# PSUM banks pooled into one four-bank evacuation tensor, engine steps reordered, and first and last bodies split into halves in a raw-semaphore attention kernel

A Trainium2 kernel in raw Bass, reviewed for correctness before it was run.

## The reference

~~~python
import numpy as np
import jax
import jax.numpy as jnp
def _softmax(x, axis=-1):
    return jax.nn.softmax(x, axis=axis)
def _gelu(x):
    return jax.nn.gelu(x, approximate=True)
def _silu(x):
    return jax.nn.silu(x)
def _sigmoid(x):
    return jax.nn.sigmoid(x)
def _layernorm(x, axis=-1, eps=1e-05):
    m = jnp.mean(x, axis=axis, keepdims=True)
    v = jnp.var(x, axis=axis, keepdims=True)
    return (x - m) / jnp.sqrt(v + eps)
def _scatter_add(tgt, idx, src, axis=0):
    return tgt.at[idx].add(src)
def _segment_sum(src, seg, n):
    return jax.ops.segment_sum(src, seg, n)
kernel_name = 'mk_rec_standalone_d1_rec_r8_585824'
def setup_inputs(seed: int=0):
    np.random.seed(seed)
    _w = jnp.asarray
    def _rec_inputs():
        import jax
        import jax.numpy as jnp
        _rk = jax.random.key(seed)
        r_x = -0.000154596 + 0.999967 * jax.random.normal(jax.random.fold_in(_rk, 1), (2048, 64, 128), jnp.float32)
        return r_x
    r_x = _rec_inputs()
    def _L0_rec_setup():
        import jax, jax.numpy as jnp
        import numpy as np
        B, F, E = (2048, 64, 128)
        ATT_D, HEADS = (32, 4)
        def _split_heads(t):
            b, f, _ = t.shape
            return t.reshape(b, f, HEADS, ATT_D).transpose(2, 0, 1, 3)
        key = jax.random.key(seed)
        k0, k1, k2, k3, k4 = jax.random.split(key, 5)
        return {'x': jax.random.normal(k0, (B, F, E), dtype=jnp.float32), 'W_query': jax.random.normal(k1, (E, ATT_D * HEADS), dtype=jnp.float32) * 0.05, 'W_key': jax.random.normal(k2, (E, ATT_D * HEADS), dtype=jnp.float32) * 0.05, 'W_value': jax.random.normal(k3, (E, ATT_D * HEADS), dtype=jnp.float32) * 0.05, 'W_res': jax.random.normal(k4, (E, ATT_D * HEADS), dtype=jnp.float32) * 0.05}
    _L0_rec_all = _L0_rec_setup()
    _L0_rec_in = {k: v for k, v in _L0_rec_all.items() if k in ('W_query', 'W_key', 'W_value', 'W_res')}
    del _L0_rec_all
    return {'r_x': r_x, 'L0_rec_W_query': _L0_rec_in['W_query'], 'L0_rec_W_key': _L0_rec_in['W_key'], 'L0_rec_W_value': _L0_rec_in['W_value'], 'L0_rec_W_res': _L0_rec_in['W_res']}
def reference(r_x, L0_rec_W_query, L0_rec_W_key, L0_rec_W_value, L0_rec_W_res):
    import jax
    import jax.numpy as jnp
    def _L0_rec_ref(x, W_query, W_key, W_value, W_res):
        import jax, jax.numpy as jnp
        import numpy as np
        B, F, E = (2048, 64, 128)
        ATT_D, HEADS = (32, 4)
        def _split_heads(t):
            b, f, _ = t.shape
            return t.reshape(b, f, HEADS, ATT_D).transpose(2, 0, 1, 3)
        q = _split_heads(jnp.einsum('bfe,ed->bfd', x, W_query))
        k = _split_heads(jnp.einsum('bfe,ed->bfd', x, W_key))
        v = _split_heads(jnp.einsum('bfe,ed->bfd', x, W_value))
        scores = jnp.einsum('hbqd,hbkd->hbqk', q, k)
        attn = jax.nn.softmax(scores, axis=-1)
        out = jnp.einsum('hbqk,hbkd->hbqd', attn, v)
        out = out.transpose(1, 2, 0, 3).reshape(x.shape[0], x.shape[1], HEADS * ATT_D)
        out = out + jnp.einsum('bfe,ed->bfd', x, W_res)
        return jax.nn.relu(out)
    y = _L0_rec_ref(r_x, L0_rec_W_query, L0_rec_W_key, L0_rec_W_value, L0_rec_W_res)
    return y
_drawn_inputs = setup_inputs
def setup_inputs(seed=0):
    import zlib
    import numpy as np
    out = dict(_drawn_inputs(seed))
    spreads = {}
    factors = {}
    for name, (base, spread) in spreads.items():
        noise = np.random.default_rng([zlib.crc32(name.encode()), seed]).standard_normal(out[name].shape)
        drawn = base * np.exp(spread * noise) if base else spread * noise
        out[name] = jnp.asarray(drawn.astype(out[name].dtype))
    for name, factor in factors.items():
        out[name] = (out[name] * factor).astype(out[name].dtype)
    return out
~~~

## The kernel before

This version passed the check below.

~~~python
from contextlib import ExitStack
import concourse.bass as bass
from concourse import mybir
F32 = mybir.dt.float32
F32R = mybir.dt.float32r
ALU = mybir.AluOpType
ACT = mybir.ActivationFunctionType
AX_X = mybir.AxisListType.X
P = 128
HEADS = 4
D = 32
F = 64
BLK = 32
PAIRS = 2
SEQS = 2
TILES = 8
HALF = 2
GROUPS = TILES // HALF
BANK = 512
TOK = TILES * P
GTOK = HALF * P
QTOK = BANK
VW = D + 1
RING = 4
PAIR = 2
def attention_program(nc, x, w_query, w_key, w_value, w_res, out):
    B, _, E = x.shape
    COLS = HEADS * D
    assert E == P and COLS == P and x.shape[1] == F and F * SEQS == P
    N = B // (SEQS * TILES)
    assert N * SEQS * TILES == B and N % RING == 0 and N > 2 * RING
    x_blocks = x.rearrange("(n u s) (g t) (b i) -> n b t (u s g) i", u=TILES, s=SEQS, t=BLK, i=BLK)
    out_bodies = out.rearrange("(n u s) f e -> n (s f) u e", u=TILES, s=SEQS)
    with ExitStack() as ctx:
        def sb(name, shape, dt=F32):
            return ctx.enter_context(nc.sbuf_tensor(name, shape, dt))
        def banks(name, n=1):
            return ctx.enter_context(nc.psum_tensor(name, [P, n * BANK], F32))
        def sem(name):
            return ctx.enter_context(nc.semaphore(name))
        ident = sb("ident", [P, P])
        w_raw = sb("w_raw", [P, 4, COLS])
        w_hi = sb("w_hi", [P, 4, COLS], F32R)
        w_lo = sb("w_lo", [P, 4, COLS], F32R)
        x_in = sb("x_in", [P, 2, TOK])
        x_t = sb("x_t", [P, TOK])
        x_hi = [sb(f"x_hi{n}", [P, TOK], F32R) for n in range(PAIR)]
        x_lo = [sb(f"x_lo{n}", [P, TOK], F32R) for n in range(PAIR)]
        y = sb("y", [P, 2, TILES, COLS])
        qk = sb("qk", [P, 2, TOK])
        vr = [sb(f"vr{n}", [P, 4, GROUPS, HALF, PAIRS, VW]) for n in range(RING)]
        v_diag = [sb(f"v_diag{n}", [P, SEQS, GROUPS, HALF, PAIRS, 2, VW]) for n in range(2)]
        row_max = sb("row_max", [P, HEADS * TILES])
        shifted = [sb(f"shifted{n}", [P, TILES, HEADS, F]) for n in range(2)]
        probs_t = sb("probs_t", [P, GROUPS, HALF * PAIRS, P])
        inv_sum = sb("inv_sum", [P, TILES, HEADS])
        attn = sb("attn", [P, 2, TILES, HEADS, D])
        ps_so = banks("ps_so", HEADS)
        ps_qk, ps_vr = banks("ps_qk"), banks("ps_vr")
        ps_pt = [banks(f"ps_pt{n}") for n in range(2)]
        w_loaded = sem("w_loaded")
        x_loaded = [sem(f"x_loaded{n}") for n in range(2)]
        y_stored = [sem(f"y_stored{n}") for n in range(2)]
        ident_zero, ident_ready = sem("ident_zero"), sem("ident_ready")
        ones_ready, diag_zero = sem("ones_ready"), sem("diag_zero")
        whi_ready, wlo_ready = sem("whi_ready"), sem("wlo_ready")
        xt_done, xhi_ready, xlo_ready = sem("xt_done"), sem("xhi_ready"), sem("xlo_ready")
        s_done, max_ready, shifted_ready = sem("s_done"), sem("max_ready"), sem("shifted_ready")
        v_moved = sem("v_moved")
        o_done, inv_ready, attn_ready, y_ready = sem("o_done"), sem("inv_ready"), sem("attn_ready"), sem("y_ready")
        qk_done, qk_ready = sem("qk_done"), sem("qk_ready")
        vr_done, vr_ready = sem("vr_done"), sem("vr_ready")
        pt_done, pt_ready, sum_ready = sem("pt_done"), sem("pt_ready"), sem("sum_ready")
        block = ctx.enter_context(nc.Block())
        def run(step):
            for i in range(N + 2):
                step(i, i % RING)
        def run_looped(engine, step):
            for i in range(PAIR):
                step(i, i)
            with engine.Fori(1, N // PAIR - 1) as ring:
                for n in range(PAIR):
                    step(ring * PAIR + n, n)
            for i in range(N - PAIR, N + 1):
                step(i, i % PAIR)
        def has(i):
            return not isinstance(i, int) or 0 <= i < N
        def upto(i, g):
            return i * GROUPS + g + 1
        def halves(i, a):
            return i * 2 + a + 1
        def dma_count(i, n, each):
            return (i - n % 2) * (8 * each) + 16 * each
        @block.sync
        def _(sp):
            def load(i, n):
                for b in range(E // BLK):
                    sp.dma_start(x_in[b * BLK:(b + 1) * BLK, n % 2].rearrange("t (c i) -> t c i", i=BLK),
                                 x_blocks[i, b]).then_inc(x_loaded[n % 2], 16)
            def step(i, n):
                if has(i + 4):
                    sp.wait_ge(xt_done, i + 3)
                    load(i + 4, n)
                if has(i - 2):
                    sp.wait_ge(y_ready, i - 1)
                    sp.dma_start(out_bodies[i - 2], y[:, n % 2]).then_inc(y_stored[n % 2], 16)
            for i in range(4):
                if i >= 2:
                    sp.wait_ge(xt_done, i - 1)
                load(i, i)
            run(step)
            for n in range(2):
                sp.wait_ge(y_stored[n], 8 * N)
        @block.gpsimd
        def _(pool):
            def add_residual(i, n):
                pool.wait_ge(attn_ready, i + 1)
                if has(i - 2):
                    pool.wait_ge(y_stored[n % 2], dma_count(i - 2, n, 1))
                for b in range(2):
                    tiles, groups = slice(b * TILES // 2, (b + 1) * TILES // 2), slice(b * GROUPS // 2, (b + 1) * GROUPS // 2)
                    nc.gpsimd.tensor_tensor(
                        y[:, n % 2, tiles].rearrange("k u (p j d) -> k j (u p) d", j=2, d=D),
                        attn[:, n % 2, tiles].rearrange("k u (p j) d -> k j (u p) d", j=2),
                        vr[n][:, 2:4, groups, :, :, 0:D].rearrange("k j a t p d -> k j (a t p) d"),
                        ALU.add).then_inc(sum_ready, 1)
            def move_values(i, n, b):
                groups = slice(b * GROUPS // 2, (b + 1) * GROUPS // 2)
                pool.wait_ge(vr_ready, upto(i, b * 2 + 1))
                if has(i - 2):
                    pool.wait_ge(o_done, i - 1)
                if b == 1 and has(i - 2):
                    pool.wait_ge(sum_ready, halves(i - 2, 1))
                for j in range(2):
                    for m, seq in enumerate((1 - j, j)):
                        nc.gpsimd.tensor_copy(
                            v_diag[n % 2][j * F:(j + 1) * F, seq, groups, :, :, j].rearrange("k a t p d -> k (a t p) d"),
                            vr[n][seq * F:(seq + 1) * F, j, groups].rearrange("k a t p d -> k (a t p) d"),
                        ).then_inc(v_moved, 1)
                        if m == 0 or j == 1:
                            pool.wait_ge(v_moved, i * 8 + b * 4 + j * 2 + m + 1)
            def step(i, n):
                if has(i + 1):
                    move_values(i + 1, (n + 1) % RING, 0)
                if has(i - 1):
                    add_residual(i - 1, (n + 3) % RING)
                if has(i + 1):
                    move_values(i + 1, (n + 1) % RING, 1)
            nc.gpsimd.memset(ident[:, :], 0.0).then_inc(ident_zero, 1)
            for n in range(RING):
                last = nc.gpsimd.memset(vr[n][:, :, :, :, :, :], 1.0)
            last.then_inc(ones_ready, 1)
            for n in range(2):
                last = nc.gpsimd.memset(v_diag[n][:, :, :, :, :, :, :], 0.0)
            last.then_inc(diag_zero, 1)
            pool.wait_ge(diag_zero, 1)
            pool.wait_ge(ident_zero, 1)
            nc.gpsimd.affine_select(out=ident[:, :], in_=ident[:, :], compare_op=ALU.not_equal, fill=1.0, base=0,
                                    pattern=[[-1, P]], channel_multiplier=1).then_inc(ident_ready, 1)
            for b in range(2):
                move_values(0, 0, b)
            run(step)
        @block.tensor
        def _(pe):
            def project_qk(i, n, m, g):
                pe.wait_ge(xlo_ready, i + 1)
                if m + g > 0 or has(i - 1):
                    pe.wait_ge(qk_ready, upto(i, m * 2 + g) - 1)
                tok = slice(g * QTOK, (g + 1) * QTOK)
                nc.tensor.matmul(ps_qk[:, :], w_hi[:, m, :], x_hi[n % PAIR][:, tok], start=True, stop=False)
                nc.tensor.matmul(ps_qk[:, :], w_lo[:, m, :], x_hi[n % PAIR][:, tok], start=False, stop=False)
                nc.tensor.matmul(ps_qk[:, :], w_hi[:, m, :], x_lo[n % PAIR][:, tok], start=False,
                                 stop=True).then_inc(qk_done, 1)
            def project_vr(i, n, a):
                if a > 0 or has(i - 1):
                    pe.wait_ge(vr_ready, upto(i, a) - 1)
                w_vr_hi = w_hi[:, 2:4, :].rearrange("p w c -> p (w c)")
                w_vr_lo = w_lo[:, 2:4, :].rearrange("p w c -> p (w c)")
                for t in range(HALF):
                    ps = ps_vr[:, t * 2 * COLS:(t + 1) * 2 * COLS]
                    tok = slice((a * HALF + t) * P, (a * HALF + t + 1) * P)
                    nc.tensor.matmul(ps, x_hi[n % PAIR][:, tok], w_vr_hi, start=True, stop=False)
                    nc.tensor.matmul(ps, x_hi[n % PAIR][:, tok], w_vr_lo, start=False, stop=False)
                    last = nc.tensor.matmul(ps, x_lo[n % PAIR][:, tok], w_vr_hi, start=False, stop=True)
                last.then_inc(vr_done, 1)
            def score(i):
                for u in range(TILES):
                    for s in range(SEQS):
                        for h in range(HEADS):
                            rows, at = slice(h * D, (h + 1) * D), h * BANK + u * F
                            tok = slice((u * SEQS + s) * F, (u * SEQS + s + 1) * F)
                            last = nc.tensor.matmul(ps_so[s * F:(s + 1) * F, at:at + F], qk[rows, 0, tok],
                                                    qk[rows, 1, tok], start=True, stop=True)
                last.then_inc(s_done, 1)
            def transpose_shifted(i, n, a):
                if a >= 2 or has(i - 1):
                    pe.wait_ge(pt_ready, upto(i, a) - 2)
                for t in range(HALF):
                    for p in range(PAIRS):
                        c = t * PAIRS + p
                        pair = shifted[n % 2][:, a * HALF + t, p * 2:p * 2 + 2, :].rearrange("q j f -> q (j f)")
                        last = nc.tensor.transpose(ps_pt[a % 2][:, c * P:(c + 1) * P], pair, ident[:, :])
                last.then_inc(pt_done, 1)
            def weigh_values(i, n):
                for a in range(GROUPS):
                    for t in range(HALF):
                        for p in range(PAIRS):
                            for s in range(SEQS):
                                at = a * BANK + (t * PAIRS + p) * 2 * VW
                                last = nc.tensor.matmul(
                                    ps_so[s * F:(s + 1) * F, at:at + 2 * VW],
                                    probs_t[:, a, t * PAIRS + p, s * F:(s + 1) * F],
                                    v_diag[n % 2][:, s, a, t, p].rearrange("k j d -> k (j d)"), start=True, stop=True)
                last.then_inc(o_done, 1)
            def step(i, n):
                if has(i):
                    if has(i - 2):
                        pe.wait_ge(attn_ready, i - 1)
                    if has(i - 1):
                        pe.wait_ge(shifted_ready, i)
                    pe.wait_ge(qk_ready, upto(i, 3))
                    score(i)
                else:
                    pe.wait_ge(shifted_ready, N)
                    pe.wait_ge(attn_ready, i - 1)
                if has(i - 1):
                    transpose_shifted(i - 1, n + 1, 0)
                if has(i + 1):
                    project_qk(i + 1, n + 1, 0, 0)
                if has(i - 1):
                    transpose_shifted(i - 1, n + 1, 1)
                if has(i + 1):
                    project_vr(i + 1, n + 1, 0)
                if has(i - 1):
                    transpose_shifted(i - 1, n + 1, 2)
                if has(i + 1):
                    project_qk(i + 1, n + 1, 0, 1)
                if has(i - 1):
                    transpose_shifted(i - 1, n + 1, 3)
                if has(i + 1):
                    project_vr(i + 1, n + 1, 1)
                    project_qk(i + 1, n + 1, 1, 0)
                if has(i - 1):
                    pe.wait_ge(v_moved, (i - 1) * 8 + 8)
                    if has(i):
                        pe.wait_ge(shifted_ready, i + 1)
                    pe.wait_ge(pt_ready, upto(i - 1, 3))
                    weigh_values(i - 1, n + 1)
                if has(i + 1):
                    project_vr(i + 1, n + 1, 2)
                    project_qk(i + 1, n + 1, 1, 1)
                    project_vr(i + 1, n + 1, 3)
            pe.wait_ge(ident_ready, 1)
            pe.wait_ge(wlo_ready, 1)
            for a in range(GROUPS):
                project_qk(0, 0, a // 2, a % 2)
                project_vr(0, 0, a)
            run_looped(pe, step)
        @block.scalar
        def _(act):
            def copy_qk(i, m, g):
                act.wait_ge(qk_done, upto(i, m * 2 + g))
                if has(i - 1):
                    act.wait_ge(s_done, i)
                nc.scalar.copy(qk[:, m, g * QTOK:(g + 1) * QTOK], ps_qk[:, :]).then_inc(qk_ready, 1)
            def copy_vr(i, n, a):
                act.wait_ge(vr_done, upto(i, a))
                if has(i - 4):
                    act.wait_ge(v_moved, (i - 4) * 8 + 8)
                    act.wait_ge(sum_ready, halves(i - 4, 1))
                nc.scalar.copy(
                    vr[n][:, :, a, :, :, 0:D],
                    ps_vr[:, :].rearrange("k (t j p d) -> k j t p d", t=HALF, j=4, p=PAIRS)).then_inc(vr_ready, 1)
            def clip(i, n):
                act.wait_ge(sum_ready, halves(i, 1))
                nc.scalar.activation(y[:, n % 2].rearrange("k t c -> k (t c)"), y[:, n % 2].rearrange("k t c -> k (t c)"),
                                     ACT.Relu).then_inc(y_ready, 1)
            def exp_pt(i, a):
                act.wait_ge(pt_done, upto(i, a))
                if has(i - 1):
                    act.wait_ge(o_done, i)
                nc.scalar.activation(probs_t[:, a].rearrange("p c q -> p (c q)"), ps_pt[a % 2][:, :],
                                     ACT.Exp).then_inc(pt_ready, 1)
            def step(i, n):
                if has(i - 1):
                    exp_pt(i - 1, 0)
                if has(i + 1):
                    copy_qk(i + 1, 0, 0)
                if has(i - 1):
                    exp_pt(i - 1, 1)
                if has(i + 1):
                    copy_vr(i + 1, (n + 1) % RING, 0)
                if has(i - 1):
                    exp_pt(i - 1, 2)
                if has(i + 1):
                    copy_qk(i + 1, 0, 1)
                if has(i - 1):
                    exp_pt(i - 1, 3)
                if has(i + 1):
                    copy_vr(i + 1, (n + 1) % RING, 1)
                    copy_qk(i + 1, 1, 0)
                if has(i - 2):
                    clip(i - 2, n)
                if has(i + 1):
                    copy_vr(i + 1, (n + 1) % RING, 2)
                    copy_qk(i + 1, 1, 1)
                    copy_vr(i + 1, (n + 1) % RING, 3)
            for w, weight in enumerate((w_query, w_key)):
                act.dma_start(w_raw[:, w, :], weight).then_inc(w_loaded, 16)
            for w, weight in ((2, w_value), (3, w_res)):
                for j in range(2):
                    act.dma_start(w_raw[:, w, j * F:(j + 1) * F].rearrange("e (p d) -> e p d", p=PAIRS),
                                  weight.rearrange("e (p j d) -> e j p d", p=PAIRS, j=2)[:, j]).then_inc(w_loaded, 16)
            act.wait_ge(w_loaded, 96)
            nc.scalar.copy(w_hi[:, :, :], w_raw[:, :, :]).then_inc(whi_ready, 1)
            act.wait_ge(ones_ready, 1)
            for a in range(GROUPS):
                copy_qk(0, a // 2, a % 2)
                copy_vr(0, 0, a)
            run(step)
        @block.vector
        def _(dve):
            def transpose_x(i, n):
                dve.wait_ge(x_loaded[n % 2], dma_count(i, n, 4))
                if has(i - 1):
                    dve.wait_ge(xlo_ready, i)
                nc.vector.transpose(x_t[:, :], x_in[:, n % 2]).then_inc(xt_done, 1)
                dve.wait_ge(xt_done, i + 1)
                if has(i - 2):
                    dve.wait_ge(vr_done, upto(i - 2, 3))
                nc.vector.tensor_copy(x_hi[n % PAIR][:, :], x_t[:, :]).then_inc(xhi_ready, 1)
            def rest_of_x(i, n):
                dve.wait_ge(xhi_ready, i + 1)
                nc.vector.tensor_tensor(x_lo[n % PAIR][:, :], x_t[:, :], x_hi[n % PAIR][:, :].bitcast(F32),
                                        ALU.subtract).then_inc(xlo_ready, 1)
            def shift_scores(i, n):
                scores = ps_so[:, :].rearrange("q (h u f) -> q h u f", h=HEADS, f=F)
                dve.wait_ge(s_done, i + 1)
                nc.vector.reduce_max(row_max[:, :].rearrange("q (h u) -> q h u", h=HEADS), scores,
                                     AX_X).then_inc(max_ready, 1)
                dve.wait_ge(max_ready, i + 1)
                if has(i - 2):
                    dve.wait_ge(pt_done, upto(i - 2, 3))
                nc.vector.tensor_tensor(shifted[n % 2][:, :].rearrange("q u h f -> q h u f"), scores,
                                        row_max[:, :].rearrange("q (h u) -> q h u", h=HEADS).unsqueeze(3)
                                        .to_broadcast([P, HEADS, TILES, F]),
                                        ALU.subtract).then_inc(shifted_ready, 1)
            def normalize(i, n):
                heads = ps_so[:, :].rearrange("q (a c) -> q a c", c=BANK)[:, :, 0:HALF * HEADS * VW]
                heads = heads.rearrange("q a (m d) -> q a m d", d=VW)
                inv = inv_sum[:, :, :].rearrange("q (a t) h -> q a (t h)", t=HALF)
                dve.wait_ge(o_done, i + 1)
                nc.vector.reciprocal(inv, heads[:, :, :, D]).then_inc(inv_ready, 1)
                dve.wait_ge(inv_ready, i + 1)
                if has(i - 2):
                    dve.wait_ge(sum_ready, halves(i - 2, 1))
                nc.vector.tensor_tensor(
                    attn[:, n % 2].rearrange("q (a t) h d -> q a (t h) d", t=HALF), heads[:, :, :, 0:D],
                    inv.unsqueeze(3).to_broadcast([P, GROUPS, HALF * HEADS, D]),
                    ALU.mult).then_inc(attn_ready, 1)
            def step(i, n):
                if has(i):
                    shift_scores(i, n)
                if has(i + 2):
                    transpose_x(i + 2, (n + 2) % RING)
                if has(i - 1):
                    normalize(i - 1, n + 1)
                if has(i + 2):
                    rest_of_x(i + 2, (n + 2) % RING)
            dve.wait_ge(whi_ready, 1)
            nc.vector.tensor_tensor(w_lo[:, :, :], w_raw[:, :, :], w_hi[:, :, :].bitcast(F32),
                                    ALU.subtract).then_inc(wlo_ready, 1)
            for i in range(2):
                transpose_x(i, i)
                rest_of_x(i, i)
            run(step)
_INS = ["r_x", "L0_rec_W_query", "L0_rec_W_key", "L0_rec_W_value", "L0_rec_W_res"]
def kernel(**inputs):
    import numpy as _np
    import concourse.bacc as _bacc
    from concourse import mybir as _mybir
    from concourse.bass_utils import run_bass_kernel_spmd as _run
    nc = _bacc.Bacc("TRN2", target_bir_lowering=False, num_devices=1)
    arrays, args = {}, []
    for name in _INS:
        a = _np.ascontiguousarray(inputs[name])
        arrays[f"in_{name}_dram"] = a
        args.append(nc.dram_tensor(f"in_{name}_dram", a.shape, _mybir.dt.from_np(a.dtype), kind="ExternalInput").ap())
    shape = inputs["r_x"].shape
    out = nc.dram_tensor("out_0_dram", shape, _mybir.dt.float32, kind="ExternalOutput").ap()
    attention_program(nc, *args, out)
    r = _run(nc, [arrays], core_ids=[0])
    return r.results[0]["out_0_dram"]
~~~

## The change

The change shortens the start, the end and the steady step of the attention pipeline. The separate query/key, value/residual and transpose banks become one tensor, `ps_ev`, whose four banks rotate so that PE fills one while ACT empties another. At the start, the weights arrive in halves, and they and the first input are split in halves, so that query/key projections begin sooner. At the end, body N-2 puts its outputs in `ps_ev`, body N-1 transposes into `ps_so`, and the final normalize, residual, relu and store run in halves.

~~~diff
--- before.py
+++ after.py
@@ -55,16 +55,17 @@
         probs_t = sb("probs_t", [P, GROUPS, HALF * PAIRS, P])
         inv_sum = sb("inv_sum", [P, TILES, HEADS])
         attn = sb("attn", [P, 2, TILES, HEADS, D])
         ps_so = banks("ps_so", HEADS)
-        ps_qk, ps_vr = banks("ps_qk"), banks("ps_vr")
-        ps_pt = [banks(f"ps_pt{n}") for n in range(2)]
-        w_loaded = sem("w_loaded")
+        ps_ev = banks("ps_ev", GROUPS)
+        wqk_loaded, wvr_loaded = sem("wqk_loaded"), sem("wvr_loaded")
         x_loaded = [sem(f"x_loaded{n}") for n in range(2)]
         y_stored = [sem(f"y_stored{n}") for n in range(2)]
         ident_zero, ident_ready = sem("ident_zero"), sem("ident_ready")
         ones_ready, diag_zero = sem("ones_ready"), sem("diag_zero")
         whi_ready, wlo_ready = sem("whi_ready"), sem("wlo_ready")
+        x0_t, x0_hi, x0_lo = sem("x0_t"), sem("x0_hi"), sem("x0_lo")
+        o_half, attn_half, y_half = sem("o_half"), sem("attn_half"), sem("y_half")
         xt_done, xhi_ready, xlo_ready = sem("xt_done"), sem("xhi_ready"), sem("xlo_ready")
         s_done, max_ready, shifted_ready = sem("s_done"), sem("max_ready"), sem("shifted_ready")
         v_moved = sem("v_moved")
         o_done, inv_ready, attn_ready, y_ready = sem("o_done"), sem("inv_ready"), sem("attn_ready"), sem("y_ready")
@@ -86,8 +87,16 @@
         def has(i):
             return not isinstance(i, int) or 0 <= i < N
         def upto(i, g):
             return i * GROUPS + g + 1
+        def is_body(i, body):
+            return isinstance(i, int) and i == body
+        def bank(ps, b):
+            return ps[:, b * BANK:(b + 1) * BANK]
+        def transposed_at(i, a):
+            return bank(ps_so, a) if is_body(i, N - 1) else bank(ps_ev, a * 2 % GROUPS)
+        def outputs_at(i):
+            return ps_ev if is_body(i, N - 2) else ps_so
         def halves(i, a):
             return i * 2 + a + 1
         def dma_count(i, n, each):
             return (i - n % 2) * (8 * each) + 16 * each
@@ -98,27 +107,38 @@
                     sp.dma_start(x_in[b * BLK:(b + 1) * BLK, n % 2].rearrange("t (c i) -> t c i", i=BLK),
                                  x_blocks[i, b]).then_inc(x_loaded[n % 2], 16)
             def step(i, n):
                 if has(i + 4):
-                    sp.wait_ge(xt_done, i + 3)
+                    sp.wait_ge(xt_done, i + 2)
                     load(i + 4, n)
-                if has(i - 2):
+                if is_body(i - 2, N - 1):
+                    for b in range(2):
+                        tiles = slice(b * TILES // 2, (b + 1) * TILES // 2)
+                        sp.wait_ge(y_half, b + 1)
+                        sp.dma_start(out_bodies[i - 2][:, tiles], y[:, n % 2, tiles]).then_inc(y_stored[n % 2], 16)
+                elif has(i - 2):
                     sp.wait_ge(y_ready, i - 1)
                     sp.dma_start(out_bodies[i - 2], y[:, n % 2]).then_inc(y_stored[n % 2], 16)
-            for i in range(4):
-                if i >= 2:
-                    sp.wait_ge(xt_done, i - 1)
-                load(i, i)
+            load(0, 0)
+            sp.wait_ge(wqk_loaded, 32)
+            load(1, 1)
+            sp.wait_ge(x0_t, 2)
+            load(2, 2)
+            sp.wait_ge(xt_done, 1)
+            load(3, 3)
             run(step)
-            for n in range(2):
-                sp.wait_ge(y_stored[n], 8 * N)
+            sp.wait_ge(y_stored[0], 8 * N)
+            sp.wait_ge(y_stored[1], 8 * N + 16)
         @block.gpsimd
         def _(pool):
             def add_residual(i, n):
-                pool.wait_ge(attn_ready, i + 1)
+                if not is_body(i, N - 1):
+                    pool.wait_ge(attn_ready, i + 1)
                 if has(i - 2):
                     pool.wait_ge(y_stored[n % 2], dma_count(i - 2, n, 1))
                 for b in range(2):
+                    if is_body(i, N - 1):
+                        pool.wait_ge(attn_half, b + 1)
                     tiles, groups = slice(b * TILES // 2, (b + 1) * TILES // 2), slice(b * GROUPS // 2, (b + 1) * GROUPS // 2)
                     nc.gpsimd.tensor_tensor(
                         y[:, n % 2, tiles].rearrange("k u (p j d) -> k j (u p) d", j=2, d=D),
                         attn[:, n % 2, tiles].rearrange("k u (p j) d -> k j (u p) d", j=2),
@@ -145,40 +165,54 @@
                 if has(i - 1):
                     add_residual(i - 1, (n + 3) % RING)
                 if has(i + 1):
                     move_values(i + 1, (n + 1) % RING, 1)
+            for n in range(RING):
+                last = nc.gpsimd.memset(vr[n][:, :, :, :, :, D:VW], 1.0)
+            last.then_inc(ones_ready, 1)
             nc.gpsimd.memset(ident[:, :], 0.0).then_inc(ident_zero, 1)
-            for n in range(RING):
-                last = nc.gpsimd.memset(vr[n][:, :, :, :, :, :], 1.0)
-            last.then_inc(ones_ready, 1)
+            pool.wait_ge(ident_zero, 1)
+            nc.gpsimd.affine_select(out=ident[:, :], in_=ident[:, :], compare_op=ALU.not_equal, fill=1.0, base=0,
+                                    pattern=[[-1, P]], channel_multiplier=1).then_inc(ident_ready, 1)
             for n in range(2):
                 last = nc.gpsimd.memset(v_diag[n][:, :, :, :, :, :, :], 0.0)
             last.then_inc(diag_zero, 1)
             pool.wait_ge(diag_zero, 1)
-            pool.wait_ge(ident_zero, 1)
-            nc.gpsimd.affine_select(out=ident[:, :], in_=ident[:, :], compare_op=ALU.not_equal, fill=1.0, base=0,
-                                    pattern=[[-1, P]], channel_multiplier=1).then_inc(ident_ready, 1)
+            pool.wait_ge(ones_ready, 1)
             for b in range(2):
                 move_values(0, 0, b)
             run(step)
         @block.tensor
         def _(pe):
-            def project_qk(i, n, m, g):
-                pe.wait_ge(xlo_ready, i + 1)
-                if m + g > 0 or has(i - 1):
-                    pe.wait_ge(qk_ready, upto(i, m * 2 + g) - 1)
+            def project_qk(i, n, q):
+                g, m = q // 2, q % 2
+                if is_body(i, 0):
+                    pe.wait_ge(x0_lo, g + 1)
+                else:
+                    pe.wait_ge(xlo_ready, i)
+                if q >= 2:
+                    pe.wait_ge(qk_ready, upto(i, q - 2))
+                elif not is_body(i, 0):
+                    pe.wait_ge(vr_ready, upto(i - 1, q * 2 + 1))
                 tok = slice(g * QTOK, (g + 1) * QTOK)
-                nc.tensor.matmul(ps_qk[:, :], w_hi[:, m, :], x_hi[n % PAIR][:, tok], start=True, stop=False)
-                nc.tensor.matmul(ps_qk[:, :], w_lo[:, m, :], x_hi[n % PAIR][:, tok], start=False, stop=False)
-                nc.tensor.matmul(ps_qk[:, :], w_hi[:, m, :], x_lo[n % PAIR][:, tok], start=False,
+                ps = bank(ps_ev, (q * 2 + 1) % GROUPS)
+                nc.tensor.matmul(ps, w_hi[:, m, :], x_hi[n % PAIR][:, tok], start=True, stop=False)
+                nc.tensor.matmul(ps, w_lo[:, m, :], x_hi[n % PAIR][:, tok], start=False, stop=False)
+                nc.tensor.matmul(ps, w_hi[:, m, :], x_lo[n % PAIR][:, tok], start=False,
                                  stop=True).then_inc(qk_done, 1)
             def project_vr(i, n, a):
-                if a > 0 or has(i - 1):
-                    pe.wait_ge(vr_ready, upto(i, a) - 1)
+                if is_body(i, 0):
+                    pe.wait_ge(wlo_ready, 2)
+                if a % 2:
+                    pe.wait_ge(qk_ready, upto(i, 2 + a // 2))
+                elif is_body(i, 1):
+                    pe.wait_ge(vr_ready, a + 1)
+                elif not is_body(i, 0):
+                    pe.wait_ge(pt_ready, upto(i - 2, 2 + a // 2))
                 w_vr_hi = w_hi[:, 2:4, :].rearrange("p w c -> p (w c)")
                 w_vr_lo = w_lo[:, 2:4, :].rearrange("p w c -> p (w c)")
                 for t in range(HALF):
-                    ps = ps_vr[:, t * 2 * COLS:(t + 1) * 2 * COLS]
+                    ps = bank(ps_ev, a)[:, t * 2 * COLS:(t + 1) * 2 * COLS]
                     tok = slice((a * HALF + t) * P, (a * HALF + t + 1) * P)
                     nc.tensor.matmul(ps, x_hi[n % PAIR][:, tok], w_vr_hi, start=True, stop=False)
                     nc.tensor.matmul(ps, x_hi[n % PAIR][:, tok], w_vr_lo, start=False, stop=False)
                     last = nc.tensor.matmul(ps, x_lo[n % PAIR][:, tok], w_vr_hi, start=False, stop=True)
@@ -192,26 +226,35 @@
                             last = nc.tensor.matmul(ps_so[s * F:(s + 1) * F, at:at + F], qk[rows, 0, tok],
                                                     qk[rows, 1, tok], start=True, stop=True)
                 last.then_inc(s_done, 1)
             def transpose_shifted(i, n, a):
-                if a >= 2 or has(i - 1):
-                    pe.wait_ge(pt_ready, upto(i, a) - 2)
+                if is_body(i, 0) and a == 0:
+                    pe.wait_ge(ident_ready, 1)
+                if not is_body(i, N - 1):
+                    if a < 2:
+                        pe.wait_ge(vr_ready, upto(i + 1, a * 2))
+                    else:
+                        pe.wait_ge(pt_ready, upto(i, a - 2))
                 for t in range(HALF):
                     for p in range(PAIRS):
                         c = t * PAIRS + p
                         pair = shifted[n % 2][:, a * HALF + t, p * 2:p * 2 + 2, :].rearrange("q j f -> q (j f)")
-                        last = nc.tensor.transpose(ps_pt[a % 2][:, c * P:(c + 1) * P], pair, ident[:, :])
+                        last = nc.tensor.transpose(transposed_at(i, a)[:, c * P:(c + 1) * P], pair, ident[:, :])
                 last.then_inc(pt_done, 1)
             def weigh_values(i, n):
                 for a in range(GROUPS):
+                    if is_body(i, N - 1):
+                        pe.wait_ge(pt_ready, upto(i, a))
                     for t in range(HALF):
                         for p in range(PAIRS):
                             for s in range(SEQS):
                                 at = a * BANK + (t * PAIRS + p) * 2 * VW
                                 last = nc.tensor.matmul(
-                                    ps_so[s * F:(s + 1) * F, at:at + 2 * VW],
+                                    outputs_at(i)[s * F:(s + 1) * F, at:at + 2 * VW],
                                     probs_t[:, a, t * PAIRS + p, s * F:(s + 1) * F],
                                     v_diag[n % 2][:, s, a, t, p].rearrange("k j d -> k (j d)"), start=True, stop=True)
+                    if is_body(i, N - 1) and a == 1:
+                        last.then_inc(o_half, 1)
                 last.then_inc(o_done, 1)
             def step(i, n):
                 if has(i):
                     if has(i - 2):
@@ -221,117 +264,120 @@
                     pe.wait_ge(qk_ready, upto(i, 3))
                     score(i)
                 else:
                     pe.wait_ge(shifted_ready, N)
-                    pe.wait_ge(attn_ready, i - 1)
-                if has(i - 1):
-                    transpose_shifted(i - 1, n + 1, 0)
-                if has(i + 1):
-                    project_qk(i + 1, n + 1, 0, 0)
-                if has(i - 1):
-                    transpose_shifted(i - 1, n + 1, 1)
+                if is_body(i, 0):
+                    for a in range(1, GROUPS):
+                        project_vr(0, 0, a)
+                for a in range(GROUPS):
+                    if has(i - 1):
+                        transpose_shifted(i - 1, n + 1, a)
+                    if has(i + 1):
+                        project_qk(i + 1, n + 1, a)
                 if has(i + 1):
                     project_vr(i + 1, n + 1, 0)
                 if has(i - 1):
-                    transpose_shifted(i - 1, n + 1, 2)
-                if has(i + 1):
-                    project_qk(i + 1, n + 1, 0, 1)
-                if has(i - 1):
-                    transpose_shifted(i - 1, n + 1, 3)
-                if has(i + 1):
-                    project_vr(i + 1, n + 1, 1)
-                    project_qk(i + 1, n + 1, 1, 0)
-                if has(i - 1):
                     pe.wait_ge(v_moved, (i - 1) * 8 + 8)
+                    if has(i + 1):
+                        pe.wait_ge(shifted_ready, i + 1)
                     if has(i):
-                        pe.wait_ge(shifted_ready, i + 1)
-                    pe.wait_ge(pt_ready, upto(i - 1, 3))
+                        pe.wait_ge(pt_ready, upto(i - 1, 3))
                     weigh_values(i - 1, n + 1)
                 if has(i + 1):
-                    project_vr(i + 1, n + 1, 2)
-                    project_qk(i + 1, n + 1, 1, 1)
-                    project_vr(i + 1, n + 1, 3)
-            pe.wait_ge(ident_ready, 1)
+                    for a in range(1, GROUPS):
+                        project_vr(i + 1, n + 1, a)
             pe.wait_ge(wlo_ready, 1)
-            for a in range(GROUPS):
-                project_qk(0, 0, a // 2, a % 2)
-                project_vr(0, 0, a)
+            for q in range(GROUPS):
+                project_qk(0, 0, q)
+            project_vr(0, 0, 0)
             run_looped(pe, step)
         @block.scalar
         def _(act):
-            def copy_qk(i, m, g):
-                act.wait_ge(qk_done, upto(i, m * 2 + g))
+            def copy_qk(i, q):
+                g, m = q // 2, q % 2
+                act.wait_ge(qk_done, upto(i, q))
                 if has(i - 1):
                     act.wait_ge(s_done, i)
-                nc.scalar.copy(qk[:, m, g * QTOK:(g + 1) * QTOK], ps_qk[:, :]).then_inc(qk_ready, 1)
+                nc.scalar.copy(qk[:, m, g * QTOK:(g + 1) * QTOK], bank(ps_ev, (q * 2 + 1) % GROUPS)).then_inc(qk_ready, 1)
             def copy_vr(i, n, a):
                 act.wait_ge(vr_done, upto(i, a))
                 if has(i - 4):
                     act.wait_ge(v_moved, (i - 4) * 8 + 8)
                     act.wait_ge(sum_ready, halves(i - 4, 1))
                 nc.scalar.copy(
                     vr[n][:, :, a, :, :, 0:D],
-                    ps_vr[:, :].rearrange("k (t j p d) -> k j t p d", t=HALF, j=4, p=PAIRS)).then_inc(vr_ready, 1)
+                    bank(ps_ev, a).rearrange("k (t j p d) -> k j t p d", t=HALF, j=4, p=PAIRS)).then_inc(vr_ready, 1)
             def clip(i, n):
                 act.wait_ge(sum_ready, halves(i, 1))
                 nc.scalar.activation(y[:, n % 2].rearrange("k t c -> k (t c)"), y[:, n % 2].rearrange("k t c -> k (t c)"),
                                      ACT.Relu).then_inc(y_ready, 1)
+            def clip_half(i, n, b):
+                tiles = y[:, n % 2, b * TILES // 2:(b + 1) * TILES // 2].rearrange("k t c -> k (t c)")
+                act.wait_ge(sum_ready, halves(i, b))
+                nc.scalar.activation(tiles, tiles, ACT.Relu).then_inc(y_half, 1)
             def exp_pt(i, a):
                 act.wait_ge(pt_done, upto(i, a))
                 if has(i - 1):
                     act.wait_ge(o_done, i)
-                nc.scalar.activation(probs_t[:, a].rearrange("p c q -> p (c q)"), ps_pt[a % 2][:, :],
+                nc.scalar.activation(probs_t[:, a].rearrange("p c q -> p (c q)"), transposed_at(i, a),
                                      ACT.Exp).then_inc(pt_ready, 1)
             def step(i, n):
-                if has(i - 1):
-                    exp_pt(i - 1, 0)
-                if has(i + 1):
-                    copy_qk(i + 1, 0, 0)
-                if has(i - 1):
-                    exp_pt(i - 1, 1)
+                if is_body(i, 0):
+                    for a in range(1, GROUPS):
+                        copy_vr(0, 0, a)
+                for a in range(GROUPS):
+                    if has(i - 1):
+                        exp_pt(i - 1, a)
+                    if has(i + 1):
+                        copy_qk(i + 1, a)
                 if has(i + 1):
                     copy_vr(i + 1, (n + 1) % RING, 0)
-                if has(i - 1):
-                    exp_pt(i - 1, 2)
-                if has(i + 1):
-                    copy_qk(i + 1, 0, 1)
-                if has(i - 1):
-                    exp_pt(i - 1, 3)
-                if has(i + 1):
-                    copy_vr(i + 1, (n + 1) % RING, 1)
-                    copy_qk(i + 1, 1, 0)
-                if has(i - 2):
+                if is_body(i - 2, N - 1):
+                    for b in range(2):
+                        clip_half(i - 2, n, b)
+                elif has(i - 2):
                     clip(i - 2, n)
                 if has(i + 1):
-                    copy_vr(i + 1, (n + 1) % RING, 2)
-                    copy_qk(i + 1, 1, 1)
-                    copy_vr(i + 1, (n + 1) % RING, 3)
+                    for a in range(1, GROUPS):
+                        copy_vr(i + 1, (n + 1) % RING, a)
             for w, weight in enumerate((w_query, w_key)):
-                act.dma_start(w_raw[:, w, :], weight).then_inc(w_loaded, 16)
+                act.dma_start(w_raw[:, w, :], weight).then_inc(wqk_loaded, 16)
             for w, weight in ((2, w_value), (3, w_res)):
                 for j in range(2):
                     act.dma_start(w_raw[:, w, j * F:(j + 1) * F].rearrange("e (p d) -> e p d", p=PAIRS),
-                                  weight.rearrange("e (p j d) -> e j p d", p=PAIRS, j=2)[:, j]).then_inc(w_loaded, 16)
-            act.wait_ge(w_loaded, 96)
-            nc.scalar.copy(w_hi[:, :, :], w_raw[:, :, :]).then_inc(whi_ready, 1)
+                                  weight.rearrange("e (p j d) -> e j p d", p=PAIRS, j=2)[:, j]).then_inc(wvr_loaded, 16)
+            act.wait_ge(wqk_loaded, 32)
+            nc.scalar.copy(w_hi[:, 0:2, :], w_raw[:, 0:2, :]).then_inc(whi_ready, 1)
+            act.wait_ge(wvr_loaded, 64)
+            nc.scalar.copy(w_hi[:, 2:4, :], w_raw[:, 2:4, :]).then_inc(whi_ready, 1)
             act.wait_ge(ones_ready, 1)
-            for a in range(GROUPS):
-                copy_qk(0, a // 2, a % 2)
-                copy_vr(0, 0, a)
+            for q in range(GROUPS):
+                copy_qk(0, q)
+            copy_vr(0, 0, 0)
             run(step)
         @block.vector
         def _(dve):
             def transpose_x(i, n):
                 dve.wait_ge(x_loaded[n % 2], dma_count(i, n, 4))
-                if has(i - 1):
-                    dve.wait_ge(xlo_ready, i)
+                if is_body(i, 1):
+                    dve.wait_ge(x0_lo, 2)
+                else:
+                    dve.wait_ge(xlo_ready, i - 1)
                 nc.vector.transpose(x_t[:, :], x_in[:, n % 2]).then_inc(xt_done, 1)
-                dve.wait_ge(xt_done, i + 1)
+                dve.wait_ge(xt_done, i)
                 if has(i - 2):
                     dve.wait_ge(vr_done, upto(i - 2, 3))
                 nc.vector.tensor_copy(x_hi[n % PAIR][:, :], x_t[:, :]).then_inc(xhi_ready, 1)
+            def first_x(a):
+                tok = slice(a * QTOK, (a + 1) * QTOK)
+                nc.vector.transpose(x_t[:, tok], x_in[:, 0, tok]).then_inc(x0_t, 1)
+                dve.wait_ge(x0_t, a + 1)
+                nc.vector.tensor_copy(x_hi[0][:, tok], x_t[:, tok]).then_inc(x0_hi, 1)
+                dve.wait_ge(x0_hi, a + 1)
+                nc.vector.tensor_tensor(x_lo[0][:, tok], x_t[:, tok], x_hi[0][:, tok].bitcast(F32),
+                                        ALU.subtract).then_inc(x0_lo, 1)
             def rest_of_x(i, n):
-                dve.wait_ge(xhi_ready, i + 1)
+                dve.wait_ge(xhi_ready, i)
                 nc.vector.tensor_tensor(x_lo[n % PAIR][:, :], x_t[:, :], x_hi[n % PAIR][:, :].bitcast(F32),
                                         ALU.subtract).then_inc(xlo_ready, 1)
             def shift_scores(i, n):
                 scores = ps_so[:, :].rearrange("q (h u f) -> q h u f", h=HEADS, f=F)
@@ -345,9 +391,9 @@
                                         row_max[:, :].rearrange("q (h u) -> q h u", h=HEADS).unsqueeze(3)
                                         .to_broadcast([P, HEADS, TILES, F]),
                                         ALU.subtract).then_inc(shifted_ready, 1)
             def normalize(i, n):
-                heads = ps_so[:, :].rearrange("q (a c) -> q a c", c=BANK)[:, :, 0:HALF * HEADS * VW]
+                heads = outputs_at(i)[:, :].rearrange("q (a c) -> q a c", c=BANK)[:, :, 0:HALF * HEADS * VW]
                 heads = heads.rearrange("q a (m d) -> q a m d", d=VW)
                 inv = inv_sum[:, :, :].rearrange("q (a t) h -> q a (t h)", t=HALF)
                 dve.wait_ge(o_done, i + 1)
                 nc.vector.reciprocal(inv, heads[:, :, :, D]).then_inc(inv_ready, 1)
@@ -357,23 +403,48 @@
                 nc.vector.tensor_tensor(
                     attn[:, n % 2].rearrange("q (a t) h d -> q a (t h) d", t=HALF), heads[:, :, :, 0:D],
                     inv.unsqueeze(3).to_broadcast([P, GROUPS, HALF * HEADS, D]),
                     ALU.mult).then_inc(attn_ready, 1)
+            def normalize_half(i, n, b):
+                groups = slice(b * GROUPS // 2, (b + 1) * GROUPS // 2)
+                heads = ps_so[:, :].rearrange("q (a c) -> q a c", c=BANK)[:, groups, 0:HALF * HEADS * VW]
+                heads = heads.rearrange("q a (m d) -> q a m d", d=VW)
+                inv = inv_sum[:, :, :].rearrange("q (a t) h -> q a (t h)", t=HALF)[:, groups]
+                if b == 0:
+                    dve.wait_ge(o_half, 1)
+                    dve.wait_ge(attn_ready, i)
+                    dve.wait_ge(sum_ready, halves(i - 2, 1))
+                else:
+                    dve.wait_ge(o_done, i + 1)
+                nc.vector.reciprocal(inv, heads[:, :, :, D]).then_inc(inv_ready, 1)
+                dve.wait_ge(inv_ready, i + 1 + b)
+                nc.vector.tensor_tensor(
+                    attn[:, n % 2].rearrange("q (a t) h d -> q a (t h) d", t=HALF)[:, groups], heads[:, :, :, 0:D],
+                    inv.unsqueeze(3).to_broadcast([P, GROUPS // 2, HALF * HEADS, D]),
+                    ALU.mult).then_inc(attn_half, 1)
             def step(i, n):
                 if has(i):
                     shift_scores(i, n)
                 if has(i + 2):
                     transpose_x(i + 2, (n + 2) % RING)
-                if has(i - 1):
+                if is_body(i - 1, N - 1):
+                    for b in range(2):
+                        normalize_half(i - 1, n + 1, b)
+                elif has(i - 1):
                     normalize(i - 1, n + 1)
                 if has(i + 2):
                     rest_of_x(i + 2, (n + 2) % RING)
-            dve.wait_ge(whi_ready, 1)
-            nc.vector.tensor_tensor(w_lo[:, :, :], w_raw[:, :, :], w_hi[:, :, :].bitcast(F32),
-                                    ALU.subtract).then_inc(wlo_ready, 1)
-            for i in range(2):
-                transpose_x(i, i)
-                rest_of_x(i, i)
+            def split_weights(w, count):
+                dve.wait_ge(whi_ready, count)
+                nc.vector.tensor_tensor(w_lo[:, w, :], w_raw[:, w, :], w_hi[:, w, :].bitcast(F32),
+                                        ALU.subtract).then_inc(wlo_ready, 1)
+            split_weights(slice(0, 2), 1)
+            dve.wait_ge(x_loaded[0], 64)
+            first_x(0)
+            first_x(1)
+            split_weights(slice(2, 4), 2)
+            transpose_x(1, 1)
+            rest_of_x(1, 1)
             run(step)
 _INS = ["r_x", "L0_rec_W_query", "L0_rec_W_key", "L0_rec_W_value", "L0_rec_W_res"]
 def kernel(**inputs):
     import numpy as _np
~~~

## The check

The check is the build for the chip, then a run in the instruction-level simulator with its race detector on. The run must end, and the outputs must be finite and agree with the reference within bounds. The ways it can end:

A. it passes
B. a data race: two accesses to the same memory (SBUF, PSUM or DRAM) that nothing orders, a PSUM bank conflict among them
C. a semaphore race: a wait that different increments can meet, or an increment or clear that is not ordered with a wait and can change what the wait sees
D. deadlock or hang: instructions wait on each other for ever, whether the build finds the cycle, the simulator stops, or the run times out
E. NaN or inf turns up in an output or on the way
F. wrong values: finite, but they differ from the reference by more than the check allows
G. a read of memory that was never written or still holds another tile's data, or an access out of bounds
H. the build refuses the kernel: no space, an operand or instruction that the hardware rules do not allow, or a check of the builder such as low-precision accumulation
I. the chip stops the program with an error

## The review, before the run

Here N = 128, and PE loops over bodies 2 to 125. Every `is_body` case (0, 1, N-2, N-1) occurs at a Python-integer step.

**`ps_ev` in steady state, step i.**
- Bank 0 holds transpose 0, transpose 2, then vr 0. The waits are `vr_ready` upto(i,0), `pt_ready` upto(i-1,0) and `pt_ready` upto(i-1,2).
- Bank 2 is the same with vr 2, `pt_ready` 1 and `pt_ready` 3.
- Bank 1 holds qk 0, qk 2, vr 1. The waits are `vr_ready` upto(i,1), `qk_ready` upto(i+1,0) and `qk_ready` upto(i+1,2).
- Bank 3 holds qk 1, qk 3, vr 3, guarded alike.
- Each wait names the ACT read that last emptied the bank.

**`ps_ev`, first bodies.** Body 0 has fresh banks, with `qk_ready` 1 and 2 before reuse. vr 1 and vr 3 wait for 3 and 4. Body 1 takes `pe.wait_ge(vr_ready, a + 1)` for banks 0 and 2, because no transposes exist yet.

**Body 126 outputs in `ps_ev`.** This place deserves the least trust.
- `pt_ready` ≥ 508 covers the exp reads of banks 0 and 2.
- `vr_ready` ≥ 511, waited for before transpose 1, covers bank 1.
- The bank 3 read, `copy_vr(127, 3, 3)`, is increment 512, which PE never names directly.
- ACT issues that copy in step 126, before `exp_pt(126, ·)` in step 127. ACT is a strict FIFO, so `pt_ready` 508 implies the copy is finished.
- The old kernel already relied on later increments covering earlier instructions, for example one `ones_ready` for four memsets, and `vr_done` covering qk reads of `x_hi`.

**`ps_so` at the end.** Transposes of body 127 follow `pe.wait_ge(shifted_ready, N)`, so both score reads are over. Outputs of body 125 were retired by `attn_ready` ≥ 126 before score(127). `weigh_values(127)` waits for `pt_ready` per bank. `normalize_half` reads banks 0–1 after `o_half` while PE and ACT use 2–3, so no bank is shared. Dropping the old `attn_ready` wait at step 128 is safe, because nothing writes `ps_ev` afterwards.

**Shifted counts.** Body 0 uses `x0_*`, so `xt_done`, `xhi_ready` and `xlo_ready` equal i after body i. SP waits `xt_done` ≥ i+2 before load i+4, PE waits `xlo_ready` ≥ i, and DVE waits `xlo_ready` ≥ i-1 before reusing `x_t`. Load 2 waits for both half transposes (`x0_t` ≥ 2).

**Tail counts.**
- `inv_ready` reaches 127 after body 126, then 128 and 129, matching `i + 1 + b`.
- `sum_ready` reaches 255 and 256, matching `halves(127, b)`.
- `y_stored[0]` totals 64·16 = 1024. `y_stored[1]` totals 63·16 + 32 = 1040 = 8N + 16.
- `normalize_half` waits `attn_ready` ≥ 127 before overwriting `inv_sum`, and `sum_ready` ≥ 252 before reusing `attn[1]`.
- The halves of `y` (tiles 0–3 and 4–7) are disjoint across Pool, ACT and SP.

**Weights.** `wqk_loaded` totals 32 and `wvr_loaded` totals 64. PE takes `wlo_ready` 1 for qk and 2 for vr.

**Progress.** PE runs weigh(i-1) before vr(i+1, 1..3). Its `v_moved` needs vr(i-1, 3), issued two steps earlier. ACT's `clip(i-2)` needs Pool step i-1, which needs only PE and ACT step i-1. At startup, `copy_vr(0, 0, 1..3)` sit at the head of ACT's step 0, and their projections come right after `score(0)` in PE's step 0. No cycle was found.

**Initialisation.** The memset now fills only column `D:VW` of `vr`. ACT fills `0:D` before any read, and Pool waits for `ones_ready`. The access pattern has unmerged dimensions, but they collapse to stride 33 by 64. The old six-free-dimension `v_diag` memset already built. `ident_ready` is waited for before the first transpose.

**Numerics.** `q // 2, q % 2` is used identically in projection and copy. Half transposes are multiples of 32 columns, so the block layout is unchanged. PSUM use stays at eight banks.

Chances: A 0.87, B 0.05, C 0.02, D 0.02, E 0.00, F 0.01, G 0.01, H 0.02, I 0.00.
Forecast: A.

## The result

The version passed the check. It also gave the right result on a Trainium2 chip.

## Why

No run with a part left out is shown, so the explanation rests on the code, the simulator pass and the right result on the chip.

**The four rotating banks.** Each bank of `ps_ev` is refilled several times in a step. At the head of PE step i the waits form a staircase. Transposes 0 and 1 use `pe.wait_ge(vr_ready, upto(i + 1, a * 2))`, and projections 0 and 1 use `pe.wait_ge(vr_ready, upto(i - 1, q * 2 + 1))`. In terms of the step these are the copies of vr 0, 1, 2 and 3 of body i, each for the bank about to be written.

Later in the step `pe.wait_ge(pt_ready, upto(i - 2, 2 + a // 2))` keeps vr 0 off a bank that the exponential still reads. For vr 2 it repeats the count that PE has already waited for before `weigh_values`. No earlier wait covers vr 0: the last one before it names the copy of qk 1, which ACT issues before its third exponential. A count one lower would let PE write bank 0 under an ACT read (not run).

**The gap in the staircase.** In step 127 there is no projection, so nothing names the copy of vr 3 of body 127, increment 512 of `vr_ready`. `weigh_values` of body 126 nevertheless writes all four banks. ACT issues that copy at the end of its step 126 and the exponentials of body 126 in step 127. PE waits for `pt_ready` ≥ 508, the last of those exponentials. ACT runs in order, so the copy is finished by then. Had the copy of vr 3 of body 127 alone been placed after those exponentials, nothing would have kept the bank 3 writes off its read (not run). Moving the copies of vr 1 and 2 as well would instead have hung, because transpose 1 waits for `vr_ready` ≥ 511 and the second exponential waits for transpose 1 (not run).

**The last body in `ps_so`.** `pe.wait_ge(shifted_ready, N)` ends the score reads before the transposes overwrite them. Body 126 wrote its outputs to `ps_ev`, so no output of it can be lost. Each output bank then waits for its own exponential, `pe.wait_ge(pt_ready, upto(i, a))`. After `o_half` the Vector engine reads banks 0 and 1 while PE and ACT have only 2 and 3 left.

**Counts moved by one.** Body 0 signals on `x0_t`, `x0_hi` and `x0_lo`, so body i leaves the steady input semaphores at i. All users moved together: `sp.wait_ge(xt_done, i + 2)`, `pe.wait_ge(xlo_ready, i)`, `dve.wait_ge(xhi_ready, i)`. One wait left at the old value would have asked for an increment further on. For `dve.wait_ge(xt_done, i + 1)` that increment comes later on the same engine, which would hang.

**The tail.** `y_stored[1]` receives 63 stores of 16 and two half stores, 1040 in all, which is `8 * N + 16`. Waiting only for `8 * N` could let the program end before a half store had landed. `inv_ready` goes from 127 to 128 and 129, as `i + 1 + b` asks. The two halves of `inv_sum`, `attn` and `y` are disjoint.

**Layout.** `g, m = q // 2, q % 2` stands in both the projection and the copy. Had only one side changed its order, queries and keys would have been mixed, with finite wrong values.

**A wait that carries no load.** `pe.wait_ge(vr_ready, a + 1)` for body 1 asks for 1 and 3, but PE has already waited for `vr_ready` ≥ 4 before projection 1 of that body.

The evidence does not settle which other waits are redundant, nor whether the version is faster.

## On a chip

A simulator pass leaves open whether two engines ever touch one PSUM bank and quadrant together in real timing, which the Trainium skill's page "PSUM — Partial Sum Buffer" says raises an error and spoils data. The same page calls ScalarE's queue strict FIFO, and the indirect order for bank 3 rests on that. One right result on the chip agrees with both but does not bound every timing.

## The review in hindsight

The forecast was right. The step that decided it was the search for a bank read that PE overwrites without naming it: "The bank 3 read, `copy_vr(127, 3, 3)`, is increment 512, which PE never names directly." The review then placed that copy and the exponentials in ACT's program order instead of calling a missing wait a race, and showed that the older, passing kernel leaned on the same kind of order. The tail totals, 1040 and `i + 1 + b`, were worked out with numbers and hold.

There is one small flaw. The progress argument says Pool step i-1 "needs only PE and ACT step i-1". The residual add also waits for `attn_ready`, which the Vector engine raises in `normalize`, after `transpose_x` in the same step. That link goes on to input loads and to projections from an earlier PE step, so no cycle appears, but the chain as written left it out.

## What to carry to other kernels

When separate PSUM buffers are merged into rotating banks, list for each bank every write and the read that last emptied it, then repeat the list for the first and last trips, where some of the waiting steps drop out. Where a wait is missing there, look for a later engine instruction (not a sequencer nop, whose increment can fire before earlier work completes) on the reader's in-order queue that the writer does wait for, and add a wait if there is none. When one trip is moved to its own semaphores, recount every wait on the old ones, and when a last store is split, recount the final total.
